# Per-bank split of the attention-score stage (scores, maxima, centring), with a reordered start-up on the scalar and vector engines

A Trainium2 kernel in raw Bass, reviewed for correctness before it was run.

## The reference

~~~python
import numpy as np
import jax
import jax.numpy as jnp
def _softmax(x, axis=-1):
    return jax.nn.softmax(x, axis=axis)
def _gelu(x):
    return jax.nn.gelu(x, approximate=True)
def _silu(x):
    return jax.nn.silu(x)
def _sigmoid(x):
    return jax.nn.sigmoid(x)
def _layernorm(x, axis=-1, eps=1e-05):
    m = jnp.mean(x, axis=axis, keepdims=True)
    v = jnp.var(x, axis=axis, keepdims=True)
    return (x - m) / jnp.sqrt(v + eps)
def _scatter_add(tgt, idx, src, axis=0):
    return tgt.at[idx].add(src)
def _segment_sum(src, seg, n):
    return jax.ops.segment_sum(src, seg, n)
kernel_name = 'mk_flamingo_gated_d1_seqx_r4_1e13eb'
def setup_inputs(seed: int=0):
    np.random.seed(seed)
    _w = jnp.asarray
    def _rec_inputs():
        import jax
        import jax.numpy as jnp
        _rk = jax.random.key(seed)
        x = -0.0002928 + 1 * jax.random.normal(jax.random.fold_in(_rk, 1), (2, 1024, 256), jnp.float32)
        _lenS = 1024 - jax.random.randint(jax.random.fold_in(_rk, 7), (2,), 0, max(1, 1024 // 4) + 1, jnp.int32)
        _lenS2 = 77 - jax.random.randint(jax.random.fold_in(_rk, 8), (2,), 0, max(1, 77 // 4) + 1, jnp.int32)
        _ctx_1024P = jax.random.normal(jax.random.fold_in(_rk, 11), (2, 16, 256), jnp.float32)
        _ctx_1024c = jax.random.dirichlet(jax.random.fold_in(_rk, 511), 0.3 * jnp.ones((16,), jnp.float32), (2, 77))
        _ctx_1024t = jnp.einsum('bsk,bkd->bsd', _ctx_1024c, _ctx_1024P)
        _ctx_1024t = _ctx_1024t * jax.lax.rsqrt(jnp.mean(jnp.square(_ctx_1024t)) + 1e-12) * 0.953939
        ctx_1024 = -1.52775e-05 + 0.999936 * (_ctx_1024t + 0.3 * jax.random.normal(jax.random.fold_in(_rk, 611), (2, 77, 256), jnp.float32))
        _g = jax.random.normal(jax.random.fold_in(_rk, 9001), (2, 1), jnp.float32)
        _g = jnp.sign(_g) * jnp.maximum(jnp.abs(_g), 1.0) + (_g == 0) * 1.0
        g_xattn = _g[0]
        g_ffn = _g[1]
        return (x, ctx_1024, g_xattn, g_ffn)
    x, ctx_1024, g_xattn, g_ffn = _rec_inputs()
    def _L0_xattn_setup():
        import jax, jax.numpy as jnp
        import numpy as np
        DIM = 256
        NUM_HEADS = 8
        HEAD_DIM = 64
        INNER = NUM_HEADS * HEAD_DIM
        key = jax.random.key(seed)
        ks = jax.random.split(key, 7)
        B, N, M = (8, 128, 1024)
        x = jax.random.normal(ks[0], (B, N, DIM), dtype=jnp.float32)
        context = jax.random.normal(ks[1], (B, M, DIM), dtype=jnp.float32)
        s_in = 1.0 / np.sqrt(DIM)
        s_inner = 1.0 / np.sqrt(INNER)
        Wq = jax.random.normal(ks[2], (DIM, INNER), dtype=jnp.float32) * s_in
        Wk = jax.random.normal(ks[3], (DIM, INNER), dtype=jnp.float32) * s_in
        Wv = jax.random.normal(ks[4], (DIM, INNER), dtype=jnp.float32) * s_in
        Wo = jax.random.normal(ks[5], (INNER, DIM), dtype=jnp.float32) * s_inner
        bo = jax.random.normal(ks[6], (DIM,), dtype=jnp.float32) * 0.01
        return {'x': x, 'context': context, 'Wq': Wq, 'Wk': Wk, 'Wv': Wv, 'Wo': Wo, 'bo': bo}
    _L0_xattn_all = _L0_xattn_setup()
    _L0_xattn_in = {k: v for k, v in _L0_xattn_all.items() if k in ('Wq', 'Wk', 'Wv', 'Wo', 'bo')}
    del _L0_xattn_all
    def _L0_ffn_setup():
        import jax, jax.numpy as jnp
        import numpy as np
        def fixed_quant(x, width, frac_width):
            scale = jnp.float32(2.0 ** frac_width)
            imax = jnp.float32(2 ** (width - 1) - 1)
            imin = jnp.float32(-2 ** (width - 1))
            return jnp.clip(jnp.round(x * scale), imin, imax) / scale
        IN_F, HID_F, OUT_F = (256, 1024, 256)
        B, S = (4, 512)
        ACT_Q = (8, 4)
        W_Q = (8, 6)
        BIAS_Q = (8, 6)
        def quantized_linear(x, w, b):
            xq = fixed_quant(x, *ACT_Q)
            wq = fixed_quant(w, *W_Q)
            bq = fixed_quant(b, *BIAS_Q)
            return jnp.einsum('bsi,oi->bso', xq, wq) + bq
        def quantized_relu(x):
            return jax.nn.relu(fixed_quant(x, *ACT_Q))
        key = jax.random.key(seed)
        k_x, k_w1, k_b1, k_w2, k_b2 = jax.random.split(key, 5)
        x = jax.random.normal(k_x, (B, S, IN_F), dtype=jnp.float32)
        w1 = jax.random.normal(k_w1, (HID_F, IN_F), dtype=jnp.float32) / np.sqrt(IN_F)
        b1 = jax.random.normal(k_b1, (HID_F,), dtype=jnp.float32) / np.sqrt(IN_F)
        w2 = jax.random.normal(k_w2, (OUT_F, HID_F), dtype=jnp.float32) / np.sqrt(HID_F)
        b2 = jax.random.normal(k_b2, (OUT_F,), dtype=jnp.float32) / np.sqrt(HID_F)
        return {'x': x, 'w1': w1, 'b1': b1, 'w2': w2, 'b2': b2}
    _L0_ffn_all = _L0_ffn_setup()
    _L0_ffn_in = {k: v for k, v in _L0_ffn_all.items() if k in ('w1', 'b1', 'w2', 'b2')}
    del _L0_ffn_all
    return {'x': x, 'ctx_1024': ctx_1024, 'g_xattn': g_xattn, 'g_ffn': g_ffn, 'L0_xattn_Wq': _L0_xattn_in['Wq'], 'L0_xattn_Wk': _L0_xattn_in['Wk'], 'L0_xattn_Wv': _L0_xattn_in['Wv'], 'L0_xattn_Wo': _L0_xattn_in['Wo'], 'L0_xattn_bo': _L0_xattn_in['bo'], 'L0_ffn_w1': _L0_ffn_in['w1'], 'L0_ffn_b1': _L0_ffn_in['b1'], 'L0_ffn_w2': _L0_ffn_in['w2'], 'L0_ffn_b2': _L0_ffn_in['b2']}
def reference(x, ctx_1024, g_xattn, g_ffn, L0_xattn_Wq, L0_xattn_Wk, L0_xattn_Wv, L0_xattn_Wo, L0_xattn_bo, L0_ffn_w1, L0_ffn_b1, L0_ffn_w2, L0_ffn_b2):
    import jax
    import jax.numpy as jnp
    def _L0_xattn_ref(x, context, Wq, Wk, Wv, Wo, bo):
        import jax, jax.numpy as jnp
        import numpy as np
        DIM = 256
        NUM_HEADS = 8
        HEAD_DIM = 64
        INNER = NUM_HEADS * HEAD_DIM
        B, N, _ = x.shape
        M = context.shape[1]
        scale = HEAD_DIM ** (-0.5)
        q = (x @ Wq).reshape(B, N, NUM_HEADS, HEAD_DIM).transpose(0, 2, 1, 3)
        k = (context @ Wk).reshape(B, M, NUM_HEADS, HEAD_DIM).transpose(0, 2, 1, 3)
        v = (context @ Wv).reshape(B, M, NUM_HEADS, HEAD_DIM).transpose(0, 2, 1, 3)
        attn = jax.nn.softmax(jnp.einsum('bhnd,bhmd->bhnm', q, k) * scale, axis=-1)
        out = jnp.einsum('bhnm,bhmd->bhnd', attn, v)
        out = out.transpose(0, 2, 1, 3).reshape(B, N, INNER)
        return out @ Wo + bo
    def _L0_ffn_ref(x, w1, b1, w2, b2):
        import jax, jax.numpy as jnp
        import numpy as np
        def fixed_quant(x, width, frac_width):
            scale = jnp.float32(2.0 ** frac_width)
            imax = jnp.float32(2 ** (width - 1) - 1)
            imin = jnp.float32(-2 ** (width - 1))
            return jnp.clip(jnp.round(x * scale), imin, imax) / scale
        IN_F, HID_F, OUT_F = (256, 1024, 256)
        B, S = (4, 512)
        ACT_Q = (8, 4)
        W_Q = (8, 6)
        BIAS_Q = (8, 6)
        def quantized_linear(x, w, b):
            xq = fixed_quant(x, *ACT_Q)
            wq = fixed_quant(w, *W_Q)
            bq = fixed_quant(b, *BIAS_Q)
            return jnp.einsum('bsi,oi->bso', xq, wq) + bq
        def quantized_relu(x):
            return jax.nn.relu(fixed_quant(x, *ACT_Q))
        h = quantized_linear(x, w1, b1)
        h = quantized_relu(h)
        out = quantized_linear(h, w2, b2)
        return out
    x = x + jnp.tanh(g_xattn[0]) * _L0_xattn_ref(_layernorm(x, axis=-1), ctx_1024, L0_xattn_Wq, L0_xattn_Wk, L0_xattn_Wv, L0_xattn_Wo, L0_xattn_bo)
    x = x + jnp.tanh(g_ffn[0]) * _L0_ffn_ref(_layernorm(x, axis=-1), L0_ffn_w1, L0_ffn_b1, L0_ffn_w2, L0_ffn_b2)
    return x
_drawn_inputs = setup_inputs
def setup_inputs(seed=0):
    import zlib
    import numpy as np
    out = dict(_drawn_inputs(seed))
    spreads = {}
    factors = {'L0_xattn_bo': 4.159}
    for name, (base, spread) in spreads.items():
        noise = np.random.default_rng([zlib.crc32(name.encode()), seed]).standard_normal(out[name].shape)
        drawn = base * np.exp(spread * noise) if base else spread * noise
        out[name] = jnp.asarray(drawn.astype(out[name].dtype))
    for name, factor in factors.items():
        out[name] = (out[name] * factor).astype(out[name].dtype)
    return out
~~~

## The kernel before

This version passed the check below.

Parts that the change does not touch are left out, as marked.

~~~python
from contextlib import ExitStack
import concourse.bass as bass
from concourse import mybir
ALU = mybir.AluOpType
ACT = mybir.ActivationFunctionType
AX = mybir.AxisListType
F32 = mybir.dt.float32
BF16 = mybir.dt.bfloat16
F32R = mybir.dt.float32r
I8 = mybir.dt.int8
P = 128
B, N, D = 2, 1024, 256
M = 77
H, HD = 8, 64
INNER = H * HD
F = 1024
DK = D // P
PAIRS = H // 2
HALF = H // 2 * M
HM = H * M
MP = 2 * M
MW = 80
HMP = H * MW
MC = HMP // P
FC = F // P
TB = N // P
TILES = B * TB
TP = TILES // 2
SCALE = float(HD) ** -0.5
EPS = 1e-5
AQ, WQ = 16.0, 64.0
WARM = 6
FIRST_OF = tuple(range(0, TILES, 2))
BIAS_IN = {TILES - 5: (TILES - 9, TILES - 8), TILES - 4: (TILES - 7, TILES - 6), TILES - 3: (TILES - 5, TILES - 4),
           TILES - 2: (TILES - 3,), TILES - 1: (TILES - 2,)}
K_LAST = TILES - 4
ACT_STATS = range(2)
HEAD0 = 1
WIN = 32
FLANK = WIN // 2
WINDOWS = HMP // 2 // WIN
EVEN = ((0, 0), (1, 0), (2, 0), (3, 1)), ((4, 1), (5, 2), (2, 1), (7, 2)), ((8, 3), (9, 3), (6, 2), (7, 3))
ODD = ((2, 0), (3, 1), (0, 0), (1, 0)), ((2, 1), (7, 2), (4, 1), (5, 2)), ((6, 2), (7, 3), (8, 3), (9, 3))
assert HEAD0 + M <= MW and HMP % P == 0 and 2 * MW == 5 * WIN and P == 4 * WIN
PARTS = ((0, 0), (0, 1), (1, 0))
def flamingo_kernel(nc, x, ctx_in, g_xattn, g_ffn, wq, wk, wv, wo, bo, w1, b1, w2, b2, out):
    x_v = x.rearrange("b (p t) d -> p b t d", p=P)
    out_v = out.rearrange("b (p t) d -> p b t d", p=P)
    with ExitStack() as stack:
        def sb(name, shape, dt=F32):
            return stack.enter_context(nc.sbuf_tensor(name, shape, dt))
        def ps(name, shape):
            return stack.enter_context(nc.psum_tensor(name, shape, F32))
        def sem(name):
            return stack.enter_context(nc.semaphore(name))
        def words_of(name, shape):
            with nc.sbuf_tensor(name + "_words", shape, F32R) as words:
# ... lines 58 to 98 left out
        xT = sb("xT", [P, 2, 2, DK, P], F32R)
        mx = sb("mx", [P, 2, H])
        probs_words, probs = words_of("probs", [P, 2, HMP])
        den = sb("den", [P, 2, H])
# ... lines 103 to 126 left out
        tr_banks = tr_ps[:, :].rearrange("p (a m) -> p a m", a=2)
        sc_v = sc_ps[:, :, 0:HALF].rearrange("p a (h m) -> p a h m", m=M)
        yT_last = {T: sc_ps[:, T % 2, 0:P // 2] for T in range(TILES - 4, TILES)}
        ffn_last = {TILES - 5: of_ps[:, 0, 0:D], TILES - 4: tr_ps[:, 0:D], TILES - 3: tr_ps[:, 512:512 + D],
# ... lines 131 to 135 left out
        def values_of(j):
            return vz[:, :, 2 * j:2 * j + 2, FLANK + HEAD0:FLANK + HEAD0 + M].rearrange("p b c m -> p c b m")
        def probs_v(T):
            return probs[:, T % 2, :].rearrange("p (h m) -> p h m", m=MW)[:, :, HEAD0:HEAD0 + M]
        k_banks = tr_banks, sc_ps
# ... lines 141 to 147 left out
        def a_part(a, half):
            return a.rearrange("p (q j m) -> p q j m", q=2, m=M)[:, :, 2 * half:2 * half + 2, :]
        a_units = ((0, 0), (1, 0), (0, 1), (1, 1))
        def u_of(b, n, part):
            first, end = ((0, 2), (3, 5), (2, 3))[n]
            return u_sb[:, part, MC * b + first:MC * b + end, :].rearrange("p c n -> p (c n)")
        u_banks = {(0, 0): h_ps[:, 0, :], (0, 1): h_ps[:, 1, :], (0, 2): ffn_ps,
                   (1, 0): h_ps[:, 0, :], (1, 1): h_ps[:, 1, :], (1, 2): ffn_ps}
        x_in = [sem(f"x_in{j}") for j in range(5)]
        ctx_in_sb = sem("ctx_in_sb")
        wk_in = [sem(f"wk_in{c}") for c in range(DK)]
# ... lines 159 to 165 left out
        wqT_psum, wqT_even, wqT_odd = sem("wqT_psum"), sem("wqT_even"), sem("wqT_odd")
        a_psum, a_high, a_ready = sem("a_psum"), sem("a_high"), sem("a_ready")
        a1_copied, a1_high, a1_low = sem("a1_copied"), sem("a1_high"), sem("a1_low")
        u_copied, u_low_pool = sem("u_copied"), sem("u_low_pool")
# ... lines 170 to 175 left out
        st1_done, mv1_ready, ve1_ready, rstd1_ready = (sem(n) for n in (
            "st1_done", "mv1_ready", "ve1_ready", "rstd1_ready"))
        xn_first, xn_ready, xT_psum, xT_high, xT_ready = sem("xn_first"), sem("xn_ready"), sem("xT_psum"), sem("xT_high"), sem("xT_ready")
        scores_ready, max_ready, centered, exp_done = sem("scores_ready"), sem("max_ready"), sem("centered"), sem("exp_done")
        den_ready, rden_ready, probs_ready = sem("den_ready"), sem("rden_ready"), sem("probs_ready")
        pT_psum, pT_high, pT_low = sem("pT_psum"), sem("pT_high"), sem("pT_low")
# ... lines 182 to 191 left out
        block = stack.enter_context(nc.Block())
        def live(T):
            return 0 <= T < TILES
        @block.sync
        def _(sp):
            sp.dma_start(ctx_sb[:, 0, :], ctx_in[0, :, :]).then_inc(ctx_in_sb, 16)
            sp.dma_start(wk_sb[:, 0, :], wk[0:P, :]).then_inc(wk_in[0], 16)
            sp.dma_start(wq_sb[:, :, :], wq.rearrange("(c p) n -> p c n", p=P)).then_inc(wq_in, 16)
            sp.dma_start(x_sb[:, 0:2, :], x_v[:, 0, 0:2, :]).then_inc(x_in[0], 16)
            sp.dma_start(wv_sb[:, :, :], wv.rearrange("(c p) n -> p c n", p=P)).then_inc(wv_in, 16)
            sp.dma_start(x_sb[:, 2:4, :], x_v[:, 0, 2:4, :]).then_inc(x_in[1], 16)
            sp.dma_start(x_sb[:, 4:6, :], x_v[:, 0, 4:6, :]).then_inc(x_in[2], 16)
            sp.dma_start(wo_sb[:, :, :], wo.rearrange("(c p) n -> p c n", p=P)).then_inc(wo_in, 16)
            sp.dma_start(bo_sb[:, :], bo.rearrange("(a n) -> a n", a=1)).then_inc(bo_in, 16)
            sp.dma_start(g_sb[:, 0:1], g_xattn.rearrange("(a n) -> a n", a=1).to_broadcast([P, 1])).then_inc(g_in, 16)
            sp.dma_start(g_sb[:, 1:2], g_ffn.rearrange("(a n) -> a n", a=1).to_broadcast([P, 1])).then_inc(g_in, 16)
            sp.dma_start(w1_sb[:, :, :].rearrange("p (q e) d -> p q e d", e=2),
                         w1.rearrange("(q p e) d -> p q e d", p=P, e=2)).then_inc(w1_in, 16)
            sp.dma_start(x_sb[:, 6:8, :], x_v[:, 0, 6:8, :]).then_inc(x_in[3], 16)
            sp.dma_start(b1_sb[:, :].rearrange("p (q e) -> p q e", e=2),
                         b1.rearrange("(q p e) -> p q e", p=P, e=2)).then_inc(b1_in, 16)
            sp.dma_start(b2_sb[:, :], b2.rearrange("(a n) -> a n", a=1).to_broadcast([P, D])).then_inc(b2_in, 16)
            sp.dma_start(x_sb[:, 8:16, :], x_v[:, 1, :, :]).then_inc(x_in[4], 16)
            sp.dma_start(w2_sb[:, :, :], w2.rearrange("(c p) n -> p c n", p=P)).then_inc(w2_in, 16)
            for p in range(TP - 1):
                b, t = 2 * p // TB, 2 * p % TB
                sp.wait_ge(result_ready, 2 * p + 2)
                sp.dma_start(out_v[:, b, t:t + 2, :], x_sb[:, 2 * p:2 * p + 2, :]).then_inc(stored, 16)
            for T in range(TILES - 2, TILES):
                sp.wait_ge(result_ready, T + 1)
                sp.dma_start(out_v[:, T // TB, T % TB, :], x_sb[:, T, :]).then_inc(stored, 16)
            sp.wait_ge(stored, 16 * (TP + 1))
        @block.gpsimd
        def _(pool):
# ... lines 226 to 232 left out
            nc.gpsimd.memset(mhalf[:, :], -0.5).then_inc(consts, 1)
            def rstd_first(first, end):
                t = slice(first, end)
                pool.wait_ge(mv1_ready, end)
                if first == 0:
                    pool.wait_ge(consts, 3)
                nc.gpsimd.tensor_scalar(ve1[:, t], mv1[:, t, 1], EPS, 1.0, ALU.add, ALU.mult).then_inc(ve1_ready, 1)
                pool.wait_ge(ve1_ready, len([T for T in FIRST_OF if T <= first]))
                nc.gpsimd.tensor_tensor(rstd1[:, t], ve1[:, t], mhalf[:, 0:end - first], ALU.pow).then_inc(rstd1_ready, end - first)
            def softmax_scale(T):
                pool.wait_ge(rden_ready, T + 1)
                nc.gpsimd.tensor_tensor(probs_v(T), probs_v(T), rden[:, T % 2, :].unsqueeze(2).to_broadcast([P, H, M]),
                                        ALU.mult).then_inc(probs_ready, 1)
            def stats_on_act(T):
                return len([t for t in ACT_STATS if t <= T])
            def minus_mean_second(T):
                pool.wait_ge(x1_ready, T + 1)
# ... lines 250 to 272 left out
            def a1_parts(c):
# ... lines 274 to 276 left out
                nc.gpsimd.tensor_tensor(a_sb[:, 1, 1, c, :], a1_whole[:, c, :], a_sb[:, 0, 1, c, :].bitcast(F32),
                                        ALU.subtract).then_inc(a1_low, 1)
            def u_low(b, n):
                pool.wait_ge(u_high, 3 * b + n + 1)
                pool.wait_ge(u_copied, 1 if b == 0 else 2 + n)
                nc.gpsimd.tensor_tensor(u_of(b, n, 1), u_whole[:, n, :], u_of(b, n, 0).bitcast(F32),
                                        ALU.subtract).then_inc(u_low_pool, 1)
            def bias_parts():
                pool.wait_ge(bo_in, 16)
                nc.gpsimd.tensor_copy(bo_parts[:, 0, :], bo_sb[:, :]).then_inc(bo_high, 1)
                pool.wait_ge(bo_high, 1)
                nc.gpsimd.tensor_tensor(bo_parts[:, 1, :], bo_sb[:, :], bo_parts[:, 0, :].bitcast(F32),
                                        ALU.subtract).then_inc(bo_low, 1)
            def bias_rows(b):
                if b == 0:
# ... lines 292 to 326 left out
            for s in range(TILES):
                if live(s - 1) and s - 1 in ACT_STATS:
                    minus_mean_second(s - 1)
                    if live(s + 1):
                        softmax_scale(s + 1)
                    normalise_second(s - 1)
                else:
                    if live(s - 1):
                        normalise_second(s - 1)
                    if live(s + 1):
                        softmax_scale(s + 1)
                if s == 0:
                    a1_parts(1)
                if s % 2 == 1 and s < TILES - 4:
                    rstd_first(s + 3, s + 5)
                if s == 1:
# ... lines 343 to 347 left out
                if s >= 4:
                    hidden_widen(s - 4, 0)
                    hidden_widen(s - 4, 1)
                for T in BIAS_IN.get(s, (s - 4,) if live(s - 4) else ()):
                    add_bias(T)
            normalise_second(TILES - 1)
            hidden_widen(K_LAST + 1, 0)
            add_bias(TILES - 1)
            hidden_widen(K_LAST + 2, 0)
            hidden_widen(K_LAST + 3, 0)
        @block.scalar
        def _(act):
            def xT_copy(T):
                act.wait_ge(xT_psum, T + 1)
                nc.scalar.copy(xT[:, T % 2, 0, :, :].rearrange("p c n -> p (c n)"), xT_ps).then_inc(xT_high, 1)
            def minus_centred(T):
                act.wait_ge(mv1_ready, T + 1)
                act.wait_ge(xT_psum, T - 1)
                nc.scalar.activation(xn[:, T % 2, :], x_sb[:, T, :], ACT.Identity, bias=mv1[:, T, 0:1],
                                     scale=-1.0).then_inc(xn_ready, 1)
            def squares_second(T):
                act.wait_ge(nm2_ready, T + 1)
                nc.scalar.activation(squares[:, :], x_sb[:, T, :], ACT.Square, bias=nm2[:, T % 2, 0:1],
                                     accum_out=sq2[:, T:T + 1]).then_inc(sq2_ready, 1)
            def exponentials(T):
                act.wait_ge(rstd1_ready, T + 1)
                act.wait_ge(centered, T + 1)
                nc.scalar.activation(probs_v(T), probs_v(T), ACT.Exp, scale=rstd1[:, T:T + 1]).then_inc(exp_done, 1)
            def a_copy(n):
                c, half = a_units[n]
                act.wait_ge(a_psum, n + 1)
                nc.scalar.copy(a_part(a_sb[:, 0, 0, c, :], half), a_psum_of(c, half, 0)).then_inc(a_high, 1)
            def a1_copy(n):
                c, half = a_units[n]
                act.wait_ge(a_psum, n + 1)
                if half == 1:
                    act.wait_ge(a_ready, n + 1)
                nc.scalar.copy(a_part(a1_whole[:, c, :], half), a_psum_of(c, half, 1)).then_inc(a1_copied, 1)
            def u_copy_whole(b, n):
                act.wait_ge(u_psum, 3 * b + n + 1)
                if (b, n) == (1, 1):
                    act.wait_ge(u_low_pool, 1)
                nc.scalar.copy(u_whole[:, n, :], u_banks[b, n]).then_inc(u_copied, 1)
            def u_copy(b, n):
                act.wait_ge(u_psum, 3 * b + n + 1)
                nc.scalar.copy(u_of(b, n, 0), u_banks[b, n]).then_inc(u_high, 1)
            def pT_copy(T):
                act.wait_ge(pT_psum, T + 1)
                nc.scalar.copy(pT[:, T % 2, 0, :], pT_ps).then_inc(pT_high, 1)
            def hidden_round(k, n):
                p, half = k // 2, k % 2
                act.wait_ge(hid_psum, 2 * k + n + 1)
                if k == K_LAST + 2:
# ... lines 401 to 429 left out
                for e in range(2):
                    nc.scalar.activation(dst[:, e, :, :], src[:, e, :, :], ACT.Copy, scale=1 / (WQ * AQ)).then_inc(w2T_ready, 1)
            act.dma_start(ctx_sb[:, 1, :], ctx_in[1, :, :]).then_inc(ctx_in_sb, 16)
            act.dma_start(wk_sb[:, 1, :], wk[P:2 * P, :]).then_inc(wk_in[1], 16)
            act.wait_ge(ctxT_psum, 1)
            nc.scalar.copy(ctxT[:, :, :].rearrange("p c n -> p (c n)"), sc_ps[:, 0, 0:DK * MP]).then_inc(ctxT_ready, 1)
            act.wait_ge(k_psum, 1)
            nc.scalar.copy(kT[:, 0:2, :], k_banks[0][:, :, 0:MP]).then_inc(k01_ready, 1)
            for j in range(0, PAIRS, 2):
                act.wait_ge(wqT_psum, j + 1)
                nc.scalar.activation(wqT[:, j, :], q_banks[j], ACT.Copy, scale=-SCALE).then_inc(wqT_even, 1)
            a_copy(0)
            a1_copy(0)
            a_copy(1)
            a1_copy(1)
            a_copy(2)
            a_copy(3)
            for T in range(2):
                act.wait_ge(xT_psum, 2)
                nc.scalar.copy(xT[:, T, 0, :, :].rearrange("p c n -> p (c n)"), of_ps[:, 0, D * T:D * T + D]).then_inc(xT_high, 1)
            a1_copy(2)
            a1_copy(3)
            act.wait_ge(vz_zero, 1)
            act.wait_ge(v_psum, 1)
            nc.scalar.copy(values_of(0), values_psum(0)).then_inc(v01_ready, 1)
            minus_centred(2)
            minus_centred(3)
            act.wait_ge(v_psum, 2)
            nc.scalar.copy(values_of(1), values_psum(1)).then_inc(v23_ready, 1)
            xT_copy(2)
            exponentials(0)
            u_copy(0, 0)
            u_copy(0, 1)
            u_copy_whole(0, 1)
            u_copy(0, 2)
            minus_centred(4)
            act.wait_ge(g_in, 32)
            nc.scalar.activation(tg[:, :], g_sb[:, :], ACT.Tanh).then_inc(tg_ready, 1)
            for s in range(TILES):
                if live(s + 1):
                    exponentials(s + 1)
                pT_copy(s)
                if live(s + 3):
                    xT_copy(s + 3)
                if s - 1 in ACT_STATS:
                    squares_second(s - 1)
                if s in (3, 4):
                    rowsT_second(s - 2)
                if live(s + 4) and s > 0:
                    minus_centred(s + 4)
                if s in (2, 5):
                    rowsT_second(s - 2)
                if s == 0:
                    round_weights(w1_in, w1_sb, w1q, w1_rounded)
                if s == 1:
                    w1T_copy()
                if s == 4:
                    act.wait_ge(b1_ready, 1)
                if s >= 4:
                    hidden_round(s - 4, 0)
                if s >= 6:
                    rowsT_second(s - 2)
                if s >= 4:
                    hidden_round(s - 4, 1)
                if s == 2:
                    for n in range(2):
                        u_copy(1, n)
                        u_copy_whole(1, n)
                if s == 3:
                    u_copy(1, 2)
                    round_weights(w2_in, w2_sb, w2q, w2_rounded)
                if s == 5:
                    w2T_copy()
            hidden_round(K_LAST, 0)
            hidden_round(K_LAST, 1)
            rowsT_second(TILES - 2)
            hidden_round(K_LAST + 1, 0)
            rowsT_second(TILES - 1)
            hidden_round(K_LAST + 2, 0)
            hidden_round(K_LAST + 3, 0)
        @block.vector
        def _(dve):
            nc.vector.memset(vz[:, :, :, :], 0.0).then_inc(vz_zero, 1)
            for i in range(2):
                pads = probs[:, i, :].rearrange("p (h m) -> p h m", m=MW)
                nc.vector.memset(pads[:, :, HEAD0 + M:MW], 0.0).then_inc(pad_set, 1)
                nc.vector.memset(pads[:, 1:H, 0:HEAD0], 0.0).then_inc(pad_set, 1)
                nc.vector.memset(pads[:, 0, 0:HEAD0], 1.0).then_inc(pad_set, 1)
            def stats_first(first, end):
                dve.wait_ge(x_in[min(first, TB) // 2], 16)
                for T in range(first, end):
                    nc.vector.bn_stats(st1[:, T, :], x_sb[:, T, :]).then_inc(st1_done, 1)
                for T in range(first, end):
                    dve.wait_ge(st1_done, T + 1)
                    nc.vector.bn_aggr(mv1[:, T, :], st1[:, T, :]).then_inc(mv1_ready, 1)
            def center(T):
                i = T % 2
                dve.wait_ge(scores_ready, T + 1)
                nc.vector.tensor_reduce(mx[:, i, :].rearrange("p (a h) -> p a h", a=2), sc_v, AX.X,
                                        ALU.max).then_inc(max_ready, 1)
                dve.wait_ge(max_ready, T + 1)
                if T >= 2:
                    dve.wait_ge(pT_psum, T - 1)
                nc.vector.tensor_tensor(probs_v(T).rearrange("p (a h) m -> p a h m", a=2), sc_v,
                                        mx[:, i, :].rearrange("p (a h) -> p a h", a=2).unsqueeze(3)
                                        .to_broadcast([P, 2, H // 2, M]), ALU.subtract).then_inc(centered, 1)
            def denominators(T):
                i = T % 2
                dve.wait_ge(exp_done, T + 1)
                nc.vector.tensor_reduce(den[:, i, :], probs_v(T), AX.X,
                                        ALU.add).then_inc(den_ready, 1)
                dve.wait_ge(den_ready, T + 1)
                nc.vector.reciprocal(rden[:, i, :], den[:, i, :]).then_inc(rden_ready, 1)
            def a_low(n):
                c, half = a_units[n]
                dve.wait_ge(a_high, n + 1)
                if half == 0:
                    dve.wait_ge(a1_copied, n + 1)
                nc.vector.tensor_tensor(a_part(a_sb[:, 1, 0, c, :], half), a_psum_of(c, half, 0),
                                        a_part(a_sb[:, 0, 0, c, :], half).bitcast(F32), ALU.subtract).then_inc(a_ready, 1)
            def u_low(b, n):
                dve.wait_ge(u_high, 3 * b + n + 1)
                nc.vector.tensor_tensor(u_of(b, n, 1), u_banks[b, n], u_of(b, n, 0).bitcast(F32), ALU.subtract).then_inc(u_ready, 1)
            def rowsT_low(T):
                i = T % 2
                dve.wait_ge(xT_high, T + 1)
                nc.vector.tensor_tensor(xT[:, i, 1, :, :].rearrange("p c n -> p (c n)"), xT_ps,
                                        xT[:, i, 0, :, :].rearrange("p c n -> p (c n)").bitcast(F32),
                                        ALU.subtract).then_inc(xT_ready, 1)
            def probsT_low(T):
                dve.wait_ge(pT_high, T + 1)
                if live(T + 3):
                    dve.wait_ge(xT_high, T + 4)
                nc.vector.tensor_tensor(pT[:, T % 2, 1, :], pT_ps, pT[:, T % 2, 0, :].bitcast(F32),
                                        ALU.subtract).then_inc(pT_low, 1)
            def residual(T):
                dve.wait_ge(attn_psum, T + 1)
                nc.vector.scalar_tensor_tensor(out=x_sb[:, T, :], in0=attn_ps, scalar=tg[:, 0:1], in1=x_sb[:, T, :],
                                               op0=ALU.mult, op1=ALU.add).then_inc(x1_ready, 1)
            def residual_summed(T):
                dve.wait_ge(attn_psum, T + 1)
                nc.vector.scalar_tensor_tensor(out=x_sb[:, T, :], in0=attn_ps, scalar=tg[:, 0:1], in1=x_sb[:, T, :],
                                               op0=ALU.mult, op1=ALU.add, accum_out=sum2[:, T:T + 1]).then_inc(x1_ready, 1)
            def stats_second(T):
                dve.wait_ge(x1_ready, T + 1)
                nc.vector.bn_stats(st2[:, T % 2, :], x_sb[:, T, :]).then_inc(st2_done, 1)
                dve.wait_ge(st2_done, T + 1 - len([t for t in ACT_STATS if t <= T]))
                nc.vector.bn_aggr(mv2[:, T % 2, :], st2[:, T % 2, :]).then_inc(mv2_ready, 1)
            def result(T):
                dve.wait_ge(bias_added, T + 1)
                dve.wait_ge(ffn_psum, T + 1)
                nc.vector.scalar_tensor_tensor(out=x_sb[:, T, :], in0=ffn_of(T), scalar=tg[:, 1:2], in1=x_sb[:, T, :],
                                               op0=ALU.mult, op1=ALU.add).then_inc(result_ready, 1)
            def hidden_round(k):
# ... lines 584 to 588 left out
                for c in range(2):
                    chunk = 4 * (k % 2) + 2 + c
                    ins = nc.vector.tensor_scalar(hid_q[:, (2 * k + 1) % 4, D * c:D * c + D], h_ps[:, 1, D * c:D * c + D],
                                                  b1z[:, chunk:chunk + 1], 0.0, ALU.add, ALU.max)
                ins.then_inc(hid_rounded_dve, 1)
            def hidden_widen(k, n):
                if k == K_LAST:
                    dve.wait_ge(hid_rounded, 2 * k + n + 1)
                else:
                    dve.wait_ge(hid_rounded_dve, k - K_LAST)
                c = 4 * (k % 2) + 2 * n
                nc.vector.tensor_copy(hid[:, k // 2, c:c + 2, :, :].rearrange("p c i r -> p (c i r)"),
                                      hid_q[:, (2 * k + n) % 4, :]).then_inc(hid_ready_dve, 1)
            for j in range(1, PAIRS, 2):
                dve.wait_ge(wqT_psum, j + 1)
                nc.vector.tensor_scalar(wqT[:, j, :], q_banks[j], -SCALE, 1.0, ALU.mult, ALU.mult).then_inc(wqT_odd, 1)
            dve.wait_ge(k_psum, 2)
            nc.vector.tensor_copy(kT[:, 2:4, :], k_banks[1][:, :, 0:MP]).then_inc(k23_ready, 1)
            stats_first(0, 2)
            for T in range(2):
                dve.wait_ge(mv1_ready, T + 1)
                nc.vector.tensor_scalar(xn[:, T, :], x_sb[:, T, :], mv1[:, T, 0:1], -1.0, ALU.subtract,
                                        ALU.mult).then_inc(xn_first, 1)
            for n in range(len(a_units)):
                a_low(n)
            dve.wait_ge(xT_high, 2)
            nc.vector.tensor_tensor(xT[:, :, 1, :, :].rearrange("p i c n -> p i (c n)"),
                                    of_ps[:, 0, :].rearrange("p (i n) -> p i n", i=2),
                                    xT[:, :, 0, :, :].rearrange("p i c n -> p i (c n)").bitcast(F32),
                                    ALU.subtract).then_inc(xT_ready, 2)
            stats_first(2, 4)
            center(0)
            rowsT_low(2)
            stats_first(4, 5)
            denominators(0)
            u_low(0, 0)
            center(1)
            u_low(0, 2)
            stats_first(5, 6)
            dve.wait_ge(tg_ready, 1)
            for s in range(TILES):
                if live(s - 1) and s - 1 in ACT_STATS:
                    residual_summed(s - 1)
                elif live(s - 1):
                    residual(s - 1)
                    stats_second(s - 1)
                if live(s + 1):
                    denominators(s + 1)
                probsT_low(s)
                if live(s + 3):
                    rowsT_low(s + 3)
                if s == 4:
                    u_low(1, 2)
                if live(s - 6):
                    result(s - 6)
                if 1 <= s and live(s + 5):
                    stats_first(s + 5, s + 6)
                if live(s + 2):
                    center(s + 2)
            residual(TILES - 1)
            stats_second(TILES - 1)
            last = (TILES - 1) % 2
            dve.wait_ge(mv2_ready, TILES - len(ACT_STATS))
            nc.vector.tensor_scalar(ve2[:, last, :], mv2[:, last, 1:2], EPS, 1.0 / (AQ * AQ), ALU.add, ALU.mult).then_inc(ve2_dve, 1)
            nc.vector.tensor_scalar(nm2[:, last, :], mv2[:, last, 0:1], -1.0, 1.0, ALU.mult, ALU.mult).then_inc(ve2_dve, 1)
            hidden_widen(K_LAST, 0)
            result(TILES - 6)
            hidden_widen(K_LAST, 1)
            hidden_round(K_LAST + 1)
            hidden_widen(K_LAST + 1, 1)
            result(TILES - 5)
            hidden_round(K_LAST + 2)
            hidden_widen(K_LAST + 2, 1)
            result(TILES - 4)
            hidden_round(K_LAST + 3)
# ... lines 664 to 667 left out
        def _(pe):
# ... lines 669 to 684 left out
            def score_weights(c, half):
                for j in range(2 * half, 2 * half + 2):
                    for q in range(2):
                        rows, at = slice(HD * q, HD * q + HD), MP * (j % 2)
                        ins = nc.tensor.matmul(a_banks[c, half][:, q, at:at + MP], wqT[rows, j, P * c:P * c + P],
                                               kT[rows, j, :], start=True, stop=True, tile_position=(HD * q, 0))
                ins.then_inc(a_psum, 1)
            def output_window(b, q, w, j):
                rows, at = slice(HD * q, HD * q + HD), FLANK + WIN * w - MW * j
                chunk, row = (WINDOWS * q + w) // 4, WIN * ((WINDOWS * q + w) % 4)
                bank, col = ((0, 0), (0, D), (2, 0), (1, 0), (1, D))[chunk]
                two = w % 5 == 2
                return nc.tensor.matmul(u_banks[b, bank][row:row + WIN, col:col + D], vz[rows, b, j, at:at + WIN],
                                        wo_sb[rows, j, :], start=not two or j % 2 == 0, stop=not two or j % 2 == 1,
                                        tile_position=(HD * q, row))
            def output_weights(b):
                for r in range(3):
                    if (b, r) == (0, 1):
                        pe.wait_ge(v23_ready, 1)
                    for i in range(4):
                        even = output_window(b, 0, *EVEN[r][i])
                        odd = output_window(b, 1, *ODD[r][i])
                even.then_inc(u_psum, 1)
                odd.then_inc(u_psum, 2)
            def probsT_read(T):
                pe.wait_ge(pT_low, T + 1)
            def rowsT(T):
                pe.wait_ge(xn_ready, T - 1)
                pe.wait_ge(xT_ready, T)
                if T >= 4:
                    probsT_read(T - 4)
                for c in range(DK):
                    ins = nc.tensor.transpose(xT_ps[:, P * c:P * c + P].bitcast(F32R), xn_words[:, T % 2, P * c:P * c + P],
                                              ident_r[:, :])
                ins.then_inc(xT_psum, 1)
            def scores(T):
                pe.wait_ge(xT_high, T + 1)
                if T >= 1:
                    pe.wait_ge(centered, T)
                if T == TB:
                    pe.wait_ge(a1_high, DK)
                    pe.wait_ge(a1_low, DK)
                for p, q in PARTS:
                    if q == 1 and T == 0:
                        pe.wait_ge(a_ready, len(a_units))
                    if p == 1:
                        pe.wait_ge(xT_ready, T + 1)
                    for c in range(DK):
                        for a in range(2):
                            first, last = (c, p, q) == (0, *PARTS[0]), (c, p, q) == (DK - 1, *PARTS[-1])
                            ins = nc.tensor.matmul(sc_ps[:, a, 0:HALF], xT[:, T % 2, p, c, :],
                                                   a_sb[:, q, T // TB, c, HALF * a:HALF * a + HALF], start=first, stop=last)
                ins.then_inc(scores_ready, 1)
            def probsT(T):
                pe.wait_ge(probs_ready, T + 1)
                if T > 0:
                    probsT_read(T - 1)
                else:
                    pe.wait_ge(pad_set, 6)
                pe.wait_ge(xT_ready, min(T + 3, TILES))
                for c in range(MC):
                    ins = nc.tensor.transpose(pT_ps[:, P * c:P * c + P].bitcast(F32R), probs_words[:, T % 2, P * c:P * c + P],
                                              ident_r[:, :])
                ins.then_inc(pT_psum, 1)
            def attend(T):
                pe.wait_ge(pT_high, T + 1)
                if T > 0:
                    pe.wait_ge(x1_ready, T)
                if 1 < T < TILES - 2:
                    pe.wait_ge(x2T_ready, T - 1)
                if T == 0:
                    pe.wait_ge(u_high, 3)
                    pe.wait_ge(bo_rows, 1)
                if T == TB:
                    pe.wait_ge(u_ready, 3)
                    pe.wait_ge(u_low_pool, 3)
                    pe.wait_ge(bo_rows, 2)
                for p, q in PARTS:
                    if p == 1:
                        pe.wait_ge(pT_low, T + 1)
                    if T == 0 and q == 1:
                        pe.wait_ge(u_ready, 2)
                        pe.wait_ge(u_low_pool, 1)
                    for c in range(MC):
                        first, last = (c, p, q) == (0, *PARTS[0]), (c, p, q) == (MC - 1, *PARTS[-1])
                        ins = nc.tensor.matmul(attn_ps, pT[:, T % 2, p, P * c:P * c + P], u_sb[:, q, MC * (T // TB) + c, :],
                                               start=first, stop=last)
                ins.then_inc(attn_psum, 1)
            def quantisedT(T):
                pe.wait_ge(yq_ready, T + 1)
                if T not in yT_last:
                    pe.wait_ge(x1_ready, T + 2)
                else:
                    pe.wait_ge(centered, TILES)
                    if T - 2 in yT_last:
                        pe.wait_ge(x2T_ready, T - 1)
                ins = nc.tensor.transpose(yT_of(T).bitcast(BF16), yq[:, T % 2, :].bitcast(BF16), ident_b[:, :])
                ins.then_inc(yT_psum, 1)
            def hidden(k):
                p, half = k // 2, k % 2
                pe.wait_ge(x2T_ready, 2 * p + 2)
                if k == 0:
                    pe.wait_ge(w1T_ready, 2)
                    pe.wait_ge(u_high, 5)
                    pe.wait_ge(u_copied, 3)
                for n in range(2):
                    if k > K_LAST + 1:
                        pe.wait_ge(*((hid_rounded, K_LAST + k + 1) if n == 0 else (hid_rounded_dve, k - K_LAST - 1)))
                    elif k > 0:
                        pe.wait_ge(hid_rounded, 2 * k + n - 1)
                    for c in range(2):
                        chunk = 4 * half + 2 * n + c
                        for d in range(DK):
                            ins = nc.tensor.matmul(h_ps[:, n, D * c:D * c + D], w1T[:, d, P * chunk:P * chunk + P],
                                                   x2T[:, p, d, :, :].rearrange("p i r -> p (i r)"),
                                                   start=(d == 0), stop=(d == DK - 1))
                    ins.then_inc(hid_psum, 1)
            def ffn_half(T, half):
                p, i = T // 2, T % 2
                k = 2 * p + half
# ... lines 805 to 862 left out
            for j in range(2):
                pe.wait_ge(wqT_even, j + 1)
                pe.wait_ge(wqT_odd, j + 1)
                for c in range(DK):
                    if (j, c) == (0, 1):
                        pe.wait_ge(k23_ready, 1)
                    score_weights(c, j)
            pe.wait_ge(a_ready, 1)
            pe.wait_ge(a1_copied, 1)
            for T in range(2):
# ... lines 873 to 878 left out
            keysT(wv_sb, v_psum, (0, 1), v_banks[0])
            pe.wait_ge(a_high, len(a_units))
            pe.wait_ge(a_ready, 2)
            pe.wait_ge(a1_copied, 2)
            scores(0)
# ... lines 884 to 891 left out
            for s in range(TILES):
                if live(s + 3):
                    rowsT(s + 3)
                probsT(s)
# ... lines 896 to 906 left out
                if s >= 6:
                    ffn_out(s - 6)
                if live(s + 2):
                    scores(s + 2)
                attend(s)
# ... lines 912 to 927 left out
_INS = ['x', 'ctx_1024', 'g_xattn', 'g_ffn', 'L0_xattn_Wq', 'L0_xattn_Wk', 'L0_xattn_Wv', 'L0_xattn_Wo', 'L0_xattn_bo',
        'L0_ffn_w1', 'L0_ffn_b1', 'L0_ffn_w2', 'L0_ffn_b2']
_OUTS = [((2, 1024, 256), 'float32')]
def kernel(**inputs):
# ... lines 932 to 937 left out
    for name in _INS:
        a = _np.ascontiguousarray(inputs[name])
        arrays[f"in_{name}_dram"] = a
        args.append(nc.dram_tensor(f"in_{name}_dram", a.shape, _mybir.dt.from_np(a.dtype), kind="ExternalInput").ap())
    for i, (shape, dtype) in enumerate(_OUTS):
        dt = _mybir.dt.from_np(_np.dtype(dtype))
        args.append(nc.dram_tensor(f"out_{i}_dram", shape, dt, kind="ExternalOutput").ap())
    flamingo_kernel(nc, *args)
    r = _run(nc, [arrays], core_ids=[0])
    got = tuple(r.results[0][f"out_{i}_dram"] for i in range(len(_OUTS)))
    return got[0]
~~~

## The change

The score matmuls now finish one PSUM bank of four heads before starting the other, and each bank signals separately. For the first two tiles the vector engine can then take maxima and centre the first bank while the tensor engine fills the second. `scores_ready`, `max_ready` and `centered` count two per tile. The start-up order on the scalar and vector engines is rearranged so that tile 0's softmax begins sooner and work that does not block it fills the waiting time.

~~~diff
--- before.py
+++ after.py
@@ -370,9 +370,9 @@
                 nc.scalar.activation(squares[:, :], x_sb[:, T, :], ACT.Square, bias=nm2[:, T % 2, 0:1],
                                      accum_out=sq2[:, T:T + 1]).then_inc(sq2_ready, 1)
             def exponentials(T):
                 act.wait_ge(rstd1_ready, T + 1)
-                act.wait_ge(centered, T + 1)
+                act.wait_ge(centered, 2 * T + 2)
                 nc.scalar.activation(probs_v(T), probs_v(T), ACT.Exp, scale=rstd1[:, T:T + 1]).then_inc(exp_done, 1)
             def a_copy(n):
                 c, half = a_units[n]
                 act.wait_ge(a_psum, n + 1)
@@ -452,25 +452,29 @@
             act.wait_ge(vz_zero, 1)
             act.wait_ge(v_psum, 1)
             nc.scalar.copy(values_of(0), values_psum(0)).then_inc(v01_ready, 1)
             minus_centred(2)
-            minus_centred(3)
             act.wait_ge(v_psum, 2)
             nc.scalar.copy(values_of(1), values_psum(1)).then_inc(v23_ready, 1)
+            exponentials(0)
             xT_copy(2)
-            exponentials(0)
+            minus_centred(3)
             u_copy(0, 0)
             u_copy(0, 1)
             u_copy_whole(0, 1)
             u_copy(0, 2)
             minus_centred(4)
             act.wait_ge(g_in, 32)
             nc.scalar.activation(tg[:, :], g_sb[:, :], ACT.Tanh).then_inc(tg_ready, 1)
             for s in range(TILES):
+                if s == 0:
+                    xT_copy(3)
+                    pT_copy(0)
                 if live(s + 1):
                     exponentials(s + 1)
-                pT_copy(s)
-                if live(s + 3):
+                if s > 0:
+                    pT_copy(s)
+                if s > 0 and live(s + 3):
                     xT_copy(s + 3)
                 if s - 1 in ACT_STATS:
                     squares_second(s - 1)
                 if s in (3, 4):
@@ -515,25 +519,31 @@
                 nc.vector.memset(pads[:, :, HEAD0 + M:MW], 0.0).then_inc(pad_set, 1)
                 nc.vector.memset(pads[:, 1:H, 0:HEAD0], 0.0).then_inc(pad_set, 1)
                 nc.vector.memset(pads[:, 0, 0:HEAD0], 1.0).then_inc(pad_set, 1)
             def stats_first(first, end):
-                dve.wait_ge(x_in[min(first, TB) // 2], 16)
                 for T in range(first, end):
+                    dve.wait_ge(x_in[min(T, TB) // 2], 16)
                     nc.vector.bn_stats(st1[:, T, :], x_sb[:, T, :]).then_inc(st1_done, 1)
                 for T in range(first, end):
                     dve.wait_ge(st1_done, T + 1)
                     nc.vector.bn_aggr(mv1[:, T, :], st1[:, T, :]).then_inc(mv1_ready, 1)
-            def center(T):
-                i = T % 2
-                dve.wait_ge(scores_ready, T + 1)
-                nc.vector.tensor_reduce(mx[:, i, :].rearrange("p (a h) -> p a h", a=2), sc_v, AX.X,
-                                        ALU.max).then_inc(max_ready, 1)
-                dve.wait_ge(max_ready, T + 1)
+            def maxima(T, banks):
+                i, h = T % 2, slice(H // 2 * banks[0], H // 2 * banks[-1] + H // 2)
+                dve.wait_ge(scores_ready, 2 * T + banks[-1] + 1)
+                nc.vector.tensor_reduce(mx[:, i, h].rearrange("p (a h) -> p a h", a=len(banks)),
+                                        sc_v[:, banks[0]:banks[-1] + 1, :, :], AX.X, ALU.max).then_inc(max_ready, len(banks))
+            def subtract_maxima(T, banks):
+                i, h = T % 2, slice(H // 2 * banks[0], H // 2 * banks[-1] + H // 2)
+                dve.wait_ge(max_ready, 2 * T + banks[-1] + 1)
                 if T >= 2:
                     dve.wait_ge(pT_psum, T - 1)
-                nc.vector.tensor_tensor(probs_v(T).rearrange("p (a h) m -> p a h m", a=2), sc_v,
-                                        mx[:, i, :].rearrange("p (a h) -> p a h", a=2).unsqueeze(3)
-                                        .to_broadcast([P, 2, H // 2, M]), ALU.subtract).then_inc(centered, 1)
+                nc.vector.tensor_tensor(probs_v(T)[:, h, :].rearrange("p (a h) m -> p a h m", a=len(banks)),
+                                        sc_v[:, banks[0]:banks[-1] + 1, :, :],
+                                        mx[:, i, h].rearrange("p (a h) -> p a h", a=len(banks)).unsqueeze(3)
+                                        .to_broadcast([P, len(banks), H // 2, M]), ALU.subtract).then_inc(centered, len(banks))
+            def center(T, banks=(0, 1)):
+                maxima(T, banks)
+                subtract_maxima(T, banks)
             def denominators(T):
                 i = T % 2
                 dve.wait_ge(exp_done, T + 1)
                 nc.vector.tensor_reduce(den[:, i, :], probs_v(T), AX.X,
@@ -615,27 +625,32 @@
             nc.vector.tensor_tensor(xT[:, :, 1, :, :].rearrange("p i c n -> p i (c n)"),
                                     of_ps[:, 0, :].rearrange("p (i n) -> p i n", i=2),
                                     xT[:, :, 0, :, :].rearrange("p i c n -> p i (c n)").bitcast(F32),
                                     ALU.subtract).then_inc(xT_ready, 2)
-            stats_first(2, 4)
-            center(0)
+            stats_first(2, 3)
+            center(0, (0,))
+            center(0, (1,))
+            stats_first(3, 5)
+            denominators(0)
             rowsT_low(2)
-            stats_first(4, 5)
-            denominators(0)
+            stats_first(5, 6)
+            center(1, (0,))
             u_low(0, 0)
-            center(1)
+            center(1, (1,))
             u_low(0, 2)
-            stats_first(5, 6)
             dve.wait_ge(tg_ready, 1)
             for s in range(TILES):
                 if live(s - 1) and s - 1 in ACT_STATS:
                     residual_summed(s - 1)
                 elif live(s - 1):
                     residual(s - 1)
                     stats_second(s - 1)
+                if s == 0:
+                    probsT_low(0)
                 if live(s + 1):
                     denominators(s + 1)
-                probsT_low(s)
+                if s > 0:
+                    probsT_low(s)
                 if live(s + 3):
                     rowsT_low(s + 3)
                 if s == 4:
                     u_low(1, 2)
@@ -718,24 +733,24 @@
                                               ident_r[:, :])
                 ins.then_inc(xT_psum, 1)
             def scores(T):
                 pe.wait_ge(xT_high, T + 1)
-                if T >= 1:
-                    pe.wait_ge(centered, T)
                 if T == TB:
                     pe.wait_ge(a1_high, DK)
                     pe.wait_ge(a1_low, DK)
-                for p, q in PARTS:
-                    if q == 1 and T == 0:
-                        pe.wait_ge(a_ready, len(a_units))
-                    if p == 1:
-                        pe.wait_ge(xT_ready, T + 1)
-                    for c in range(DK):
-                        for a in range(2):
+                for a in range(2):
+                    if T >= 1:
+                        pe.wait_ge(centered, 2 * T - 1 + a)
+                    for p, q in PARTS:
+                        if q == 1 and T == 0:
+                            pe.wait_ge(a_ready, len(a_units))
+                        if p == 1:
+                            pe.wait_ge(xT_ready, T + 1)
+                        for c in range(DK):
                             first, last = (c, p, q) == (0, *PARTS[0]), (c, p, q) == (DK - 1, *PARTS[-1])
                             ins = nc.tensor.matmul(sc_ps[:, a, 0:HALF], xT[:, T % 2, p, c, :],
                                                    a_sb[:, q, T // TB, c, HALF * a:HALF * a + HALF], start=first, stop=last)
-                ins.then_inc(scores_ready, 1)
+                    ins.then_inc(scores_ready, 1)
             def probsT(T):
                 pe.wait_ge(probs_ready, T + 1)
                 if T > 0:
                     probsT_read(T - 1)
@@ -774,9 +789,9 @@
                 pe.wait_ge(yq_ready, T + 1)
                 if T not in yT_last:
                     pe.wait_ge(x1_ready, T + 2)
                 else:
-                    pe.wait_ge(centered, TILES)
+                    pe.wait_ge(centered, 2 * TILES)
                     if T - 2 in yT_last:
                         pe.wait_ge(x2T_ready, T - 1)
                 ins = nc.tensor.transpose(yT_of(T).bitcast(BF16), yq[:, T % 2, :].bitcast(BF16), ident_b[:, :])
                 ins.then_inc(yT_psum, 1)
~~~

## The check

The check is the build for the chip, then a run in the instruction-level simulator with its race detector on. The run must end, and the outputs must be finite and agree with the reference within bounds. The ways it can end:

A. it passes
B. a data race: two accesses to the same memory (SBUF, PSUM or DRAM) that nothing orders, a PSUM bank conflict among them
C. a semaphore race: a wait that different increments can meet, or an increment or clear that is not ordered with a wait and can change what the wait sees
D. deadlock or hang: instructions wait on each other for ever, whether the build finds the cycle, the simulator stops, or the run times out
E. NaN or inf turns up in an output or on the way
F. wrong values: finite, but they differ from the reference by more than the check allows
G. a read of memory that was never written or still holds another tile's data, or an access out of bounds
H. the build refuses the kernel: no space, an operand or instruction that the hardware rules do not allow, or a check of the builder such as low-precision accumulation
I. the chip stops the program with an error

## The review, before the run

**Semaphore counts.**
- `scores(T)` increments `scores_ready` once per bank, so it stands at 2T+1 and then 2T+2. `maxima` waits for `2 * T + banks[-1] + 1`, which is 2T+1 for `(0,)` and 2T+2 for `(1,)` or `(0, 1)`.
- `max_ready` and `centered` rise by `len(banks)`, so by two per tile.
- `exponentials` waits for `2 * T + 2`, and `quantisedT` for `2 * TILES` = 32.
- `scores(T)` refills bank a after `centered >= 2 * T - 1 + a`. A whole-tile centre jumps from 2T-2 to 2T and releases both banks. The split form releases bank 0 first.
- Each semaphore has one incrementing engine. All shown users are converted; a stale user in an omitted line is a small risk.

**sc_ps.** The tensor engine fills bank 1 while the vector engine reads only bank 0 through `sc_v[:, banks[0]:banks[-1] + 1, :, :]`. Start and stop flags are complete within each bank. Safe.

**Shapes.** With one bank, the reduction takes [P,1,4,77] to [P,1,4], and the broadcast and `probs_v(T)[:, h, :]` match it. Safe.

**Statistics.** `stats_first` now waits on `x_in[min(T, TB) // 2]` for each T, so the range (3,5) covers both x_in[1] and x_in[2]. The ranges (0,2), (2,3), (3,5), (5,6), then 6 to 15, keep the tile order. Safe.

**Deadlock.**
- `exponentials(0)` needs both centres of tile 0 and the first rstd. Neither needs `xT_copy(2)`.
- `minus_centred(3)` needs `mv1_ready` 4, which comes from `stats_first(3, 5)`, issued before `denominators(0)`.
- At s = 0, `probsT_low(0)` needs `xT_high` 4 and `pT_high` 1. ACT produces both before `exponentials(1)`, and `denominators(1)` follows. No cycle found.

**SBUF reuse.** `xT_copy(3)` overwrites the slot of tile 1. It waits for `rowsT(3)`, which follows `scores(1)` on the tensor engine. Safe.

**Transpose banks (least trust).**
- `pT_ps` is 640 fp32 columns, more than one 512-column bank, and `xT_ps` is 256. Their definitions are omitted, but the waits show that they share a bank.
- `rowsT` waits for `probsT_read(T - 4)`. `probsT` waits for `xT_ready`. `probsT_low` waits for `xT_high, T + 4`. Distinct columns in separate banks would need none of these.
- The Trainium skill's page "PSUM — Partial Sum Buffer" says two engines must not touch one bank and quadrant at once, even at different columns.

In the old loop, one pair was kept apart only by ACT's program order. `pT_copy(s)` waited for `pT_psum`, so `probsT(s)` had finished before `xT_copy(s + 3)` read `xT_ps`.

The new s = 0 branch runs `xT_copy(3)` and then `pT_copy(0)`. On the tensor engine, `rowsT(3)` is followed directly by `probsT(0)`. `xT_copy(3)` waits only for `xT_psum` 4, which is `rowsT(3)`.

`probsT(0)` waits for `probs_ready` 1, `pad_set` 6 and `xT_ready` 3. `xT_ready` 3 comes from `rowsT_low(2)`, not from tile 3. `probs_ready` 1 traces back through `rden_ready` to `exponentials(0)`, which ACT issues well before `xT_copy(3)`. No shown wait makes `probsT(0)` follow `xT_high` 4.

In the other direction, the shown ACT work between `exponentials(0)` and `xT_copy(3)` waits on `u_psum`, `mv1_ready`, `xT_psum` 3 and `g_in`. These would imply that `probsT(0)` is done only if `output_weights(0)` sat after it inside the loop. That call most likely sits in the omitted lines before the loop.

So a tensor-engine write and a scalar-engine read of one bank appear unordered. Putting `pT_copy(0)` before `xT_copy(3)`, or making `probsT(0)` wait for `xT_high` 4, would close this.

Other pairs on these banks hold:
- `probsT_low(0)` waits for `xT_high` 4.
- `probsT(1)` waits for `xT_ready` 4.
- `rowsT(4)` waits for `pT_low` 1.

**Numerics.** Same products in the same order within each bank. Row maxima are per head and unchanged.

Chances: A 0.31, B 0.58, C 0.02, D 0.05, E 0.01, F 0.01, G 0.01, H 0.01, I 0.00.
Forecast: B

## The result

The version failed with a data race.

~~~text
PsumBankConflict: PSUM bank conflict (core 0): PE WRITE(tr_ps) and the earlier Activation READ(tr_ps) both use PSUM bank 3, partitions 0-31, and nothing orders them: the earlier instruction is Activation instruction #29 and engine PE is only synchronized with Activation instructions through #22. Two engines may not access one 2048-byte PSUM bank within the same 32-partition quadrant at the same time, reads included and whether or not their bytes overlap (here partitions 0-127 on Activation and 0-127 on PE): the bank is one single-ported RAM per partition and the hardware does not arbitrate. On trn2 the NEFF runs to completion and NRT reports TRAINIUM_NC_ERROR_TYPE_PSUM_COLLISION (NRT_EXEC_COMPLETED_WITH_ERR, code 1004), a colliding read can return corrupted data and a colliding Activation or DVE write is mostly dropped; measured for every pairing of a PE write, an Activation read or write and a DVE read or write in one block, clean across quadrants and across banks. Order the two with a semaphore wait, or put them on different banks. (neuron-cc's scheduler fences such pairs, in a pass concourse does not run; Tile serializes the accesses to each PSUM bank.)
Prior Instruction I-490 : ACT TensorCopy wait:S[xT_psum]>=4 out=[dt.float32r@xT_set+512:[[1024, 128], [1, 256]]] in=[dt.float32@tr_ps_set+640:[[1024, 128], [1, 256]]]  update:S[xT_high]++1
Current Instruction I-1440 :  PE Matmult out=[dt.float32r@tr_ps_set+512:[[1024, 128], [1, 128]]] in=[dt.float32r@ident_r_set:[[128, 128], [1, 128]], dt.float32r@probs_words_set+512:[[1280, 128], [1, 128]]] start_tensor_calc=True stop_tensor_calc=True is_transpose=True tile_size=(128, 128) tile_position=(0, 0)  update:S[pT_psum]++1
~~~

## The repair

A later version passed the same check. Against the failing version:

~~~diff
--- before.py
+++ after.py
@@ -461,20 +461,20 @@
             u_copy(0, 0)
             u_copy(0, 1)
             u_copy_whole(0, 1)
             u_copy(0, 2)
             minus_centred(4)
             act.wait_ge(g_in, 32)
             nc.scalar.activation(tg[:, :], g_sb[:, :], ACT.Tanh).then_inc(tg_ready, 1)
             for s in range(TILES):
                 if s == 0:
+                    pT_copy(0)
                     xT_copy(3)
-                    pT_copy(0)
                 if live(s + 1):
                     exponentials(s + 1)
                 if s > 0:
                     pT_copy(s)
                 if s > 0 and live(s + 3):
                     xT_copy(s + 3)
                 if s - 1 in ACT_STATS:
                     squares_second(s - 1)
                 if s in (3, 4):
~~~

## Why

**The two accesses.** The tool names an ACT copy with `wait:S[xT_psum]>=4`, reading `tr_ps_set+640` for 256 columns and writing `xT_set+512`. A slot of `xT` holds 2 × 2 × 128 = 512 columns, so this is slot 1, and wait value 4 is T + 1. It is `xT_copy(3)`, the call that the change places first in the `s == 0` branch.

The other access is a PE transpose reading `probs_words_set+512` and writing `tr_ps_set+512`. Slot 0 of `probs` holds 640 columns, so offset 512 is chunk c = 4 of an even tile. It carries the increment of `pT_psum`, as the last chunk in `probsT` does. From tile 1 on, `pe.wait_ge(xT_ready, min(T + 3, TILES))` demands at least 4, which `rowsT_low(3)` gives only after `xT_copy(3)`. The unordered trip is therefore `probsT(0)`.

**The shared bank.** A bank holds 512 fp32 columns. `pT_ps` covers columns 0–639 of `tr_ps`, and `xT_ps` covers 640–895. The last 128 columns of the transposed probabilities share the second bank of `tr_ps` with the transposed rows; the tool calls it bank 3. The bytes are disjoint, but the rule is per bank and quadrant.

**Why nothing orders them.** On PE, `rowsT(3)` is followed by `probsT(0)`. `probsT(0)` waits for `probs_ready` 1, `pad_set` 6 and `xT_ready` 3. The third `xT_ready` comes from `rowsT_low(2)`. On ACT, `xT_copy(3)` waits for `xT_psum` 4, which is `rowsT(3)` alone.

The tool's numbers fit this. Counting ACT's two DMA starts as 1 and 2, the shown calls put `minus_centred(3)` at #22 and `xT_copy(3)` at #29. `rowsT(3)` waits for `xn_ready` 2, which `minus_centred(3)` raises. That is the last ACT instruction PE is known to follow before `probsT(0)`.

In the passing version ACT ran `pT_copy(s)` before `xT_copy(s + 3)`. `act.wait_ge(pT_psum, T + 1)` inside `pT_copy` therefore also held back the later read of `xT_ps`. The change moved both calls above `exponentials(1)` for s = 0 and, in doing so, swapped them.

**The repair.** It moves `pT_copy(0)` before `xT_copy(3)` and does nothing else. ACT now waits for `pT_psum` 1, which comes with the last chunk of `probsT(0)`, before it reads the bank for tile 3. The PE write precedes the ACT read in fact, so this is a cure and not a silencing of the check.

It adds no cycle: `probsT(0)` needs nothing from `xT_copy(3)`. `probsT_low(0)` needs `pT_high` 1 and `xT_high` 4, and both still come ahead of `exponentials(1)`.

The per-bank scores, the doubled counts of `centered`, `max_ready` and `scores_ready`, the `stats_first` ranges, the vector reordering and the move ahead of `exponentials(1)` all stay in the passing version. They did not cause the fault.

**Not settled.** The lines that place `output_weights(0)` and define `pT_ps` and `xT_ps` are left out; the column ranges above rest on the message and on the shapes. The numbering rule behind #22 and #29 is inferred from the count. Having `probsT(0)` wait for `xT_high` 4 instead would also order the pair (not run).

## On a chip

Yes, whenever the two overlap in time: the Trainium skill's page "PSUM — Partial Sum Buffer" says that a tensor-engine write against a scalar-engine read in one bank and quadrant is not arbitrated, ends the run with status 1004 and can give the reader wrong data, even at disjoint columns. Here the copy of tile 3's transposed rows would be the victim. No run shows how often the two would overlap.

## The review in hindsight

The review named the pair, the direction and the cure, and chose the right letter. The step that decided it was asking what the old ACT order had been protecting: "In the old loop, one pair was kept apart only by ACT's program order." It then listed every wait of `probsT(0)`, found that `xT_ready` 3 belongs to tile 2, and stated that "No shown wait makes `probsT(0)` follow `xT_high` 4." The first of its two remedies is the repair that passed.

It inferred the shared bank from waits that would be pointless if `pT_ps` and `xT_ps` lay in different banks. The tool's offsets 512 and 640 within `tr_ps` bear this out.

It also checked whether an earlier ACT wait might order the pair the other way and left that open only on the place of `output_weights(0)`. The message confirms that no order existed. No real flaw in the reasoning shows.

## What to carry to other kernels

When a change swaps two instructions on one engine, ask what the wait in front of the first was also doing for the second, since engine order can be the only link to another engine. For each PSUM bank, list every tensor with columns in it, including one that spills over from the bank before, and check each pair of engines in both directions by bank and quadrant rather than by bytes. Match the count in a wait to the tile it covers: in `probsT(T)`, `xT_ready` ≥ T + 3 covers the reads of tiles up to T + 2, while `xT_copy` in the same trip reads tile T + 3, so that wait does not order this pair in any trip.
